# A change to a kernel

A Trainium2 kernel in raw Bass for eight cores. Each change is traced through the code before it is run; then its result is given, and at the end why.

## The inputs

The reference program's inputs, by name, type and shape, before any split over the cores:

~~~text
L0_attn_x: float32 [4, 512, 512]
L0_attn_Wqk_w: float32 [128, 512]
L0_attn_Wqk_b: float32 [128]
L0_attn_Wv_w: float32 [64, 512]
L0_attn_Wv_b: float32 [64]
L0_attn_Wo_w: float32 [512, 64]
L0_attn_Wo_b: float32 [512]
L0_ffn_base_W: float32 [512, 512]
L0_ffn_base_b: float32 [512]
L0_ffn_router_W: float32 [15, 512]
L0_ffn_router_b: float32 [15]
L0_ffn_A: float32 [8, 16, 512]
L0_ffn_B: float32 [8, 512, 16]
L0_ffn_expert_map: int32 [15]
L0_c: float32 [4, 512]
L0_wmod: float32 [512, 3072]
L1_attn_wq: float32 [512, 512]
L1_attn_wk: float32 [512, 128]
L1_attn_wv: float32 [512, 128]
L1_attn_wo: float32 [512, 512]
L1_ffn_W: float32 [512, 512]
L1_ffn_b: float32 [512]
L1_ffn_Wq: float32 [256, 512]
L1_ffn_Wk: float32 [256, 512]
L1_ffn_A: float32 [8, 16, 512]
L1_ffn_Bm: float32 [8, 512, 16]
L1_c: float32 [4, 512]
L1_wmod: float32 [512, 3072]
~~~

## The kernel

This version passes the check below. Parts that the changes do not touch are left out, as marked.

~~~python
import concourse.bass as bass
from concourse import mybir
from contextlib import ExitStack
F32 = mybir.dt.float32
F32R = mybir.dt.float32r
BF16 = mybir.dt.bfloat16
I32 = mybir.dt.int32
ALU = mybir.AluOpType
ACT = mybir.ActivationFunctionType
AX = mybir.AxisListType
CORES = 8
P = 128
D = 512
N = 512
TT = N // P
CH = D // P
OWN = P // 2
NQ = TT * OWN
UT = NQ // P
EPS = 1e-5
GATE_MIN = 0.25
NEG = -1e30
BIG = 3e38
NMAP = 15
E, R, DK = 8, 16, 32
LORA_SCALE0 = 2.0
RING = 2
H0, HD0 = 8, 8
KV, REP, HD1 = 8, 4, 16
STEPS = 4
BLK = 32
STACK = 3 * BLK
JW = 4
MAX_AT, MAX_STEP = STACK, 48
HALF = P // 2
HEADS1 = HALF // HD1
PAD = HALF - HD0
KW = [NQ - OWN * kt for kt in range(TT)]
KOFF = [REP * sum(KW[:kt]) for kt in range(TT)]
PRW = REP * sum(KW)
KM1 = [(0, 0, 1), (1, 0, 1), (0, 1, 1), (1, 1, 1), (2, 0, 2), (3, 0, 2)]
QM1 = [(k, pr, ts) for pr in range(2) for k in range(2) for ts in ((3,), (2,), (0, 1))]
UNITS0 = H0 * TT
LAG = 2
LATE = 2
BETWEEN0 = [(3, "mx", 1), (6, "mx", 2), (7, "gate", 0, 0), (11, "gate", 0, 1), (14, "mx", 3), (15, "mod", 0, 3),
            (19, "mod", 0, 4), (22, "mx", 4), (23, "mod", 1, 0)]
UNITS1 = KV * len(KM1)
BETWEEN1 = [(0, "q", 2), (1, "mx", 0, 1), (1, "q", 3), (4, "sk", 1, 2), (5, "sq", 2, 0), (6, "sq", 2, 1),
            (8, "mx", 1, 0), (9, "sk", 1, 3), (10, "mx", 1, 1), (11, "sq", 3, 0), (12, "sq", 3, 1), (20, "mx", 2, 0), (22, "mx", 2, 1), (32, "mx", 3, 0), (34, "mx", 3, 1)]
MOD_ORDER = [0, 1, 2, 5, 3, 4]
def job_table():
    table, jobs, reads_done = {}, {}, {}
    def add(job, bank, reads=1):
        n, r = jobs.get(bank, 0), reads_done.get(bank, 0)
        table[job] = (bank, n, r, r + reads)
        jobs[bank], reads_done[bank] = n + 1, r + reads
    add("mod0.0", "A"), add("mod0.1", "T")
    for c, bank in enumerate(("X0", "X1", "X2", "K0")):
# ... lines 60 to 62 left out
    for n in range(STEPS * 2 * TT):
        add(f"x0.{n}", f"X{n % 3}")
        add(f"e0.{n}", f"K{n % 2}")
    add("mx0.0", "T")
    for _, what, *which in BETWEEN0:
        add(f"mx0.{which[0]}" if what == "mx" else f"{what}{which[0]}.{which[1]}", "T")
    add("pv0.0", "A", 2), add("pv0.1", "K2", 2)
    add("mod1.1", "T"), add("gate1.0", "T")
    for q, bank in enumerate(("X1", "X2", "K0", "K1")):
        add(f"y0.{q}", bank)
    for c, bank in enumerate(("A", "K2", "X0", "X1")):
        add(f"t1.{c}", bank)
    add("ar0.0", "X2", 2), add("ar0.1", "K0", 2)
    for q, bank in enumerate(("K1", "K2", "A", "X0")):
# ... lines 77 to 79 left out
    for c, bank in enumerate(("X2", "K0", "X1", "K1")):
# ... lines 81 to 102 left out
def ahead0(unit):
    return min(UNITS0, 6 + 2 * (unit + 1), 13 + unit)
def ahead1(unit):
    return min(STEPS * len(QM1), 10 + 4 * (unit + 1), 12 + unit + unit // 2)
JOBS = job_table()
GATES = (2, 5)
MOD_JOBS = [f"gate{layer}.{GATES.index(kind)}" if kind in GATES else f"mod{layer}.{kind}"
            for layer in range(2) for kind in MOD_ORDER]
BANKS = ["X0", "X1", "X2", "K0", "K1", "K2", "T", "A"]
def build(nc, t):
    with ExitStack() as ctx:
        def sb(name, shape, dt=F32):
            return ctx.enter_context(nc.sbuf_tensor(name, shape, dt))
        def sem(name):
            return ctx.enter_context(nc.semaphore(name))
        x = sb("x", [P, TT, D])
        xq = sb("xq", [P, UT, D])
# ... lines 120 to 122 left out
        QS = sb("QS", [P, STEPS, REP // 2, TT, 2 * OWN], F32R)
        KS = sb("KS", [P, KV, N], F32R)
        PR = sb("PR", [P, 2, PRW])
        vals = sb("vals", [P, PAD + TT * KV * P])
        strips = vals[:, PAD:].rearrange("p (t h w) -> p t h w", t=TT, h=KV)
        oT0 = sb("oT0", [H0 * HD0 + 1, N])
        oT1 = sb("oT1", [P, REP, NQ])
        sums = sb("sums", [HALF, N])
# ... lines 131 to 141 left out
        wo1 = sb("wo1", [P, CH, D])
# ... lines 143 to 150 left out
        consts = sb("consts", [P, 9])
        head_rows0, head_rows1, max_rows, bqk = consts[:, 0:4], consts[:, 4:6], consts[:, 6:8], consts[:, 8:9]
        maskq = sb("maskq", [P, N])
        maskk_f = sb("maskk_f", [P, P])
        maskk = sb("maskk", [P, P], BF16)
        ident = sb("ident", [P, P])
        identb = sb("identb", [P, P], BF16)
        pick = sb("pick", [P, P // BLK, 7 * BLK], F32R)
        ones = sb("ones", [P, P])
        fours = sb("fours", [P, P])
        epscol = sb("epscol", [P, 1])
        half = sb("half", [P, 1])
        c_in = sb("c_in", [P, 2 * CH])
# ... lines 164 to 185 left out
        def max_column(buffer, odd, k, j):
            return max_parts[buffer][:, j:j + 1, 0, k, 1 + odd].bitcast(F32)
# ... lines 188 to 194 left out
        qp_lo = hTL[:, 0:2, :].rearrange("p c (g n) -> p (c g) n", g=2)
        qk_hi, qk_lo = hTR, hTL
        QSf = QS[:, :, :, :, :].rearrange("p g r (u t) n -> p (g r u) (t n)", u=2)
        h3R, h3L = QSf[:, 0:CH, :], QSf[:, CH:2 * CH, :]
        wQK, wA1 = wq1, wk1
        junk = [w[:, :, :].rearrange("p c n -> p (c n)") for w in (wqk0, war)]
        hw = oT1[:, 0:2, :].rearrange("p a (t n) -> p (a t) n", t=2)
        hwT = oT1[:, 2:4, :].rearrange("p a (t n) -> p (a t) n", t=2)
        ps = {k: ctx.enter_context(nc.psum_tensor(k, [P, 512], F32)) for k in BANKS}
        full = {k: sem(f"full_{k}") for k in BANKS}
        read = {k: sem(f"read_{k}") for k in BANKS}
        ld = {k: sem(f"ld_{k}") for k in ("c", "x0", "x1", "x2", "x3", "consts", "qkv0", "wo0", "ffn0", "wbase",
                                          "kvq1", "wo1", "w1", "wqk1", "a1", "b1", "bias1", "xq", "out")}
        ld_mod = [sem(f"ld_mod{n}") for n in range(RING)]
        ld_first = [[sem(f"ld_first{n}_{c}") for c in range(CH)] for n in range(RING)]
        s_mstep, s_msum = sem("mod_step"), sem("mod_summed")
        s_init = sem("init")
        s_const = sem("const")
        s_rows = sem("max_rows_set")
# ... lines 214 to 222 left out
        s_pv = sem("values_done")
# ... lines 224 to 226 left out
        def bank(job):
            return ps[JOBS[job][0]]
        def free(eng, job):
            b, _, r, _ = JOBS[job]
            if r:
                eng.wait_ge(read[b], r)
        def filled(eng, job):
            b, n, _, _ = JOBS[job]
            eng.wait_ge(full[b], n + 1)
        def drained(eng, job, short=0):
            b, _, _, r = JOBS[job]
            eng.wait_ge(read[b], r - short)
        def fill(job):
            return full[JOBS[job][0]]
        def drain(job):
            return read[JOBS[job][0]]
        LN_TILES = [TT, TT, TT, UT]
        LN_AT = [sum(LN_TILES[:p]) for p in range(4)]
        XN_TILES = [n - (p > 0) for p, n in enumerate(LN_TILES)]
        BY_PE = {1: (0, 2)}
        XN_AT = [sum(XN_TILES[:p]) for p in range(5)]
        HT_AT = {1: 0, 3: CH}
        def column_parts(u):
            return [slice(0, D // 2), slice(D // 2, D)] if u == UT - 1 else [slice(0, D)]
        block = ctx.enter_context(nc.Block())
        @block.sync
        def _(sp):
            def chunks(w):
                return w.rearrange("(c p) n -> p c n", p=P)
            def row_to_all(dst, v, s):
                sp.dma_start(dst, v.rearrange("(a n) -> a n", a=1).to_broadcast([P, v.shape[0]])).then_inc(s, 16)
            def load_mod(layer, i):
                n = 6 * layer + i
                kind = MOD_ORDER[i]
                if n < RING:
                    for c in range(CH):
                        sp.dma_start(wmod[:, n, c, :], t["wmod0"][c * P:(c + 1) * P, kind * D:(kind + 1) * D])\
                            .then_inc(ld_first[n][c], 16)
                    return
                sp.wait_ge(s_msum, n - RING + 1)
                sp.dma_start(wmod[:, n % RING, :, :], chunks(t[f"wmod{layer}"])[:, :, kind * D:(kind + 1) * D])\
                    .then_inc(ld_mod[n % RING], 16)
# ... lines 269 to 273 left out
            load_mod(0, 1)
            sp.dma_start(wqk0[:, :, :], chunks(t["wqk0"])).then_inc(ld["qkv0"], 16)
            sp.dma_start(wv0[:, :, :], chunks(t["wv0"])).then_inc(ld["qkv0"], 16)
            row_to_all(bv[:, :], t["bv0"], ld["qkv0"])
            load_mod(0, 2)
            sp.dma_start(wo0[:, :], t["wo0"]).then_inc(ld["wo0"], 16)
            load_mod(0, 3)
            sp.dma_start(wbase[:, :, :], chunks(t["wbase"])).then_inc(ld["wbase"], 16)
            load_mod(0, 4)
            load_mod(0, 5)
            sp.dma_start(war[:, :, :], chunks(t["war"])).then_inc(ld["ffn0"], 16)
            sp.dma_start(wB[:, :], t["wB0"]).then_inc(ld["ffn0"], 16)
            row_to_all(bias[:, :], t["bbase"], ld["ffn0"])
            row_to_all(brout[:, :], t["brout"], ld["ffn0"])
            row_to_all(emap[:, :], t["emap"], ld["ffn0"])
            sp.wait_ge(s_init, 1)
            sp.dma_start(maskq[:, N - P:N], t["maskq"]).then_inc(ld["consts"], 16)
            sp.dma_start(maskk_f[:, :], t["maskk"]).then_inc(ld["consts"], 16)
            for i in range(3):
                load_mod(1, i)
            sp.dma_start(wk1[:, :, :], chunks(t["wk1"])).then_inc(ld["kvq1"], 16)
            sp.dma_start(wq1[:, :, :], chunks(t["wq1"])).then_inc(ld["kvq1"], 16)
            sp.dma_start(wv1[:, :, :], chunks(t["wv1"])).then_inc(ld["kvq1"], 16)
            sp.dma_start(wo1[:, :, :], chunks(t["wo1"])).then_inc(ld["wo1"], 16)
            for i in range(3, 6):
                load_mod(1, i)
            sp.wait_ge(s_wlo, CH)
            sp.dma_start(wbase[:, :, :], chunks(t["wW1"])).then_inc(ld["w1"], 16)
            sp.wait_ge(s_bg, 1)
            row_to_all(bias[:, :], t["b1"], ld["bias1"])
            filled(sp, "y1.3")
            sp.dma_start(wB[:, :], t["wB1"]).then_inc(ld["b1"], 16)
            for q in range(TT):
                drained(sp, f"y1.{q}")
            for odd in range(2):
                sp.dma_start(xq[odd * OWN:(odd + 1) * OWN, :, :], x[0:OWN, odd::2, :]).then_inc(ld["xq"], 16)
            filled(sp, "q1.1")
            sp.dma_start(wQK[:, :, :], chunks(t["wQK1"])).then_inc(ld["wqk1"], 16)
            filled(sp, "k1")
            sp.dma_start(wA1[:, :, :], chunks(t["wA1"])).then_inc(ld["a1"], 16)
            for u in range(UT):
                parts = column_parts(u)
                for i, part in enumerate(parts):
                    drained(sp, f"y3.{u}", len(parts) - 1 - i)
                    sp.dma_start(t["out"][u * P:(u + 1) * P, part], xq[:, u, part]).then_inc(ld["out"], 16)
            sp.wait_ge(ld["out"], 16 * (UT + 1))
        @block.gpsimd
        def _(gp):
            gp.memset(maskq[:, :], 0.0).then_inc(s_init, 1)
            gp.memset(ident[:, :], 0.0).then_inc(s_init, 1)
            gp.memset(epscol[:, :], EPS).then_inc(s_init, 1)
            gp.memset(half[:, :], -0.5).then_inc(s_init, 1)
            gp.wait_ge(s_init, 4)
            gp.affine_select(out=ident[:, :], in_=ident[:, :], compare_op=ALU.not_equal, fill=1.0, base=0,
                             pattern=[[-1, P]], channel_multiplier=1).then_inc(s_init, 1)
            gp.memset(ones[:, :], 1.0).then_inc(s_init, 1)
            gp.memset(pick[:, :, :].bitcast(F32), 0.0).then_inc(s_init, 1)
            gp.memset(mpad[:, :, :].bitcast(F32), 0.0).then_inc(s_init, 1)
            gp.memset(vals[:, :], 0.0).then_inc(s_init, 1)
            gp.wait_ge(s_init, 9)
            gp.memset(strips[:, :, :, HALF:HALF + HD0], float(H0 * HD0) ** 0.5).then_inc(s_init, 1)
            def deviation(p, q):
                n = LN_AT[p] + q
                gp.wait_ge(s_stats, n + 1)
                gp.tensor_tensor(vareps[:, q:q + 1], mv[:, q, 1:2], epscol[:, :], ALU.add).then_inc(s_var, 1)
                gp.wait_ge(s_var, n + 1)
                gp.tensor_tensor(rstd[:, q:q + 1], vareps[:, q:q + 1], half[:, :], ALU.pow).then_inc(s_rstd, 1)
                if q == XN_TILES[p]:
                    return
                gp.wait_ge(s_rstd, n + 1)
                gp.tensor_scalar(shifts[:, q:q + 1], mv[:, q, 0:1], rstd[:, q:q + 1], -1.0, ALU.mult, ALU.mult).then_inc(s_shift, 1)
            def bounded_gate(layer, which):
                job, n = f"gate{layer}.{which}", 2 * layer + which
                g = gate[:, which, :]
                drained(gp, job)
                gp.tensor_scalar(gsign[:, :], g, 0.0, 0.5, ALU.is_ge, ALU.subtract).then_inc(s_gstep, 1)
                gp.wait_ge(s_gstep, 3 * n + 1)
                gp.tensor_tensor(g, g, gsign[:, :], ALU.mult).then_inc(s_gstep, 1)
                gp.wait_ge(s_gstep, 3 * n + 2)
                gp.tensor_scalar(g, g, 2 * GATE_MIN, None, ALU.max).then_inc(s_gstep, 1)
                gp.wait_ge(s_gstep, 3 * n + 3)
                gp.tensor_tensor(g, g, gsign[:, :], ALU.mult).then_inc(s_gate, 1)
                gp.wait_ge(s_gate, n + 1)
            def gated(w, which, s):
                gp.tensor_tensor(w, w, gate[0:w.shape[0], which, :], ALU.mult).then_inc(s, 1)
            def gated_bias():
                gp.tensor_tensor(gbias[:, :], bias[:, :], gate[:, 1, :], ALU.mult).then_inc(s_bg, 1)
            def split(w, hi, lo, made, s_hi, s_lo):
                for c in range(CH):
                    gp.tensor_copy(hi[:, c, :], w[:, c, :]).then_inc(s_hi, 1)
                for c in range(CH):
                    gp.wait_ge(s_hi, made + c + 1)
                    gp.tensor_tensor(lo[:, c, :], w[:, c, :], hi[:, c, :].bitcast(F32), ALU.subtract).then_inc(s_lo, 1)
            gp.wait_ge(s_init, 10)
            for q in range(TT):
                deviation(0, q)
# ... lines 370 to 377 left out
            gp.wait_ge(s_wg, CH)
            split(wbase, w_hi, w_lo, 0, s_whi, s_wlo)
            gated(wB[:, :], 1, s_wg)
            gated_bias()
            for q in range(TT):
                deviation(1, q)
            gp.memset(strips[:, :, :, HALF:HALF + HD1], 1.0).then_inc(s_init, 1)
            def low_parts(p, lo, hi, src):
                for c in range(CH):
                    gp.wait_ge(s_hhi, HT_AT[p] + c + 1)
                    gp.tensor_tensor(lo[:, c, :], src[:, c, :], hi[:, c, :].bitcast(F32), ALU.subtract).then_inc(s_hlo, 1)
            low_parts(1, hTL, hTR, hT)
            gp.wait_ge(s_bg, 1)
# ... lines 391 to 397 left out
            bounded_gate(1, 1)
            gp.wait_ge(ld["wo1"], 16)
            for c in range(CH):
                gated(wo1[:, c, :], 0, s_wog)
            gp.wait_ge(ld["w1"], 16)
            for c in range(CH):
                gated(wbase[:, c, :], 1, s_wg)
            gp.wait_ge(s_wg, 2 * CH + 1)
            drained(gp, "y1.3")
            split(wbase, w_hi, w_lo, CH, s_whi, s_wlo)
            gp.wait_ge(ld["b1"], 16)
            gated(wB[:, :], 1, s_wg)
            gp.wait_ge(ld["bias1"], 16)
            gated_bias()
            gp.wait_ge(ld["wqk1"], 16)
            filled(gp, f"sq1.{STEPS - 1}.1")
            split(wQK, qk_hi, qk_lo, 0, s_qkhi, s_qklo)
# ... lines 415 to 420 left out
            for u in range(UT):
                gp.tensor_tensor(xq[:, u, :], xq[:, u, :], gbias[:, :], ALU.add).then_inc(s_xb, 1)
        def between(table, unit, modulation, gate_sum, maxima, queries=None, key_stack=None, query_stack=None):
            for at, what, *which in table:
                if at == unit:
                    {"mod": modulation, "gate": gate_sum, "mx": maxima, "q": queries, "sk": key_stack, "sq": query_stack}[what](*which)
        def modulated_scale(layer, p):
            kind = 3 * (p % 2)
            return modc[:, layer, kind, :], modc[:, layer, kind + 1, :]
        def scale_made(eng, p):
            for kind in (3 * (p % 2), 3 * (p % 2) + 1):
                drained(eng, f"mod{p // 2}.{kind}")
        @block.scalar
        def _(act):
            def modulation(layer, kind):
                job = f"mod{layer}.{kind}"
                filled(act, job)
                act.activation(modc[:, layer, kind, :], bank(job)[:, 0:CH], ACT.Identity, bias=ones[:, 0:1] if kind % 3 else 0.0)\
                    .then_inc(drain(job), 1)
            def gate_sum(layer, which):
                job = f"gate{layer}.{which}"
                filled(act, job)
                if layer:
                    act.wait_ge((s_wog, s_bg)[which], 1)
                act.activation(gate[:, which, :], bank(job)[:, :], ACT.Copy).then_inc(drain(job), 1)
            def modulated(p, c):
                shift, scale = modulated_scale(p // 2, p)
                scale_made(act, p)
                filled(act, f"t{p}.{c}")
                act.activation(hT[:, c, :], bank(f"t{p}.{c}")[:, :], ACT.Identity,
                               scale=scale[:, c:c + 1], bias=shift[:, c:c + 1]).then_inc(drain(f"t{p}.{c}"), 1)
            def normalised(p, tokens):
                for q in range(LN_TILES[p]):
                    if q in BY_PE.get(p, ()):
                        job = f"y{p - 1}.{q}"
                        act.wait_ge(s_bn, LN_AT[p] + q + 1)
                        copy(tokens[:, q, :], job, bank(job)[:, :])
                    if q == XN_TILES[p]:
                        break
                    if q in BY_PE.get(p, ()):
                        drained(act, job)
                    act.wait_ge(s_shift, XN_AT[p] + q + 1)
                    act.activation(xn[:, q, :], tokens[:, q, :], ACT.Identity, scale=rstd[:, q:q + 1], bias=shifts[:, q:q + 1])\
                        .then_inc(s_xn, 1)
            def copy(dst, job, src):
                act.activation(dst, src, ACT.Copy).then_inc(drain(job), 1)
            def key_stack(layer, job, heads, rows):
                for h in heads:
                    act.activation(KS[0:STACK, h, :], bank(job)[0:STACK, :], ACT.Identity,
                                   scale=rows[0:STACK, h % rows.shape[1]:h % rows.shape[1] + 1]).then_inc(drain(job), 1)
            act.wait_ge(ld["c"], 16)
            act.activation(c_e[:, :], c_in[:, :], ACT.Exp, scale=-1.0).then_inc(s_silu_e, 1)
# ... lines 473 to 482 left out
            filled(act, "qk0")
            act.activation(part_hi, bank("qk0")[:, :], ACT.Identity, bias=bqk).then_inc(drain("qk0"), 1)
            filled(act, "sk0.0")
            key_stack(0, "sk0.0", range(4), head_rows0)
# ... lines 487 to 489 left out
            for s in (2, 3):
                copy(QS0[0:STACK, s, :], "sq0.1", bank("sq0.1")[0:STACK, :])
            def maxima0(i):
                job, s = f"mx0.{i}", max(i - 1, 0)
                filled(act, job)
                copy(QS0[STACK:P, s, :], job, bank(job)[STACK:P, :])
            maxima0(0)
            for u in range(UNITS0):
                h, kt = u // TT, u % TT
                if kt == 0 and h >= 2:
                    act.wait_ge(s_pv, h - 1)
                filled(act, f"e0.{u}")
                act.activation(PR[:, h % 2, kt * N:(kt + 1) * N], bank(f"e0.{u}")[:, :], ACT.Exp).then_inc(drain(f"e0.{u}"), 1)
                between(BETWEEN0, u, modulation, gate_sum, maxima0)
            normalised(1, x)
            modulation(1, 1)
            for c in (0, 2):
                modulated(1, c)
            gate_sum(1, 0)
            act.wait_ge(s_lg, 1)
            act.activation(lg[:, :, 0:NMAP], lg[:, :, 0:NMAP], ACT.Exp).then_inc(s_ex, 1)
# ... lines 511 to 518 left out
            def queries_high(i):
                filled(act, f"q1.{i}")
                copy(qp_hi[:, 2 * i:2 * i + 2, :], f"q1.{i}", bank(f"q1.{i}")[:, :].rearrange("p (g n) -> p g n", g=2))
            def queries(g):
                if g % 2:
                    queries_high(g // 2)
            def key_stack1(layer, g):
                filled(act, f"sk1.{g}")
                key_stack(1, f"sk1.{g}", (2 * g, 2 * g + 1), head_rows1)
            def query_stack1(g, i):
                job = f"sq1.{g}.{i}"
                filled(act, job)
                copy(QS[0:STACK, g, i, :, :].rearrange("p t (a n) -> p t a n", a=2), job,
                     bank(job)[0:STACK, :].rearrange("p (a t n) -> p t a n", a=2, t=TT))
# ... lines 533 to 540 left out
            def maxima1(g, pr):
                job = f"mx1.{g}.{pr}"
                filled(act, job)
                copy(QS[STACK:P, g, pr, :, :].rearrange("p t n -> p (t n)"), job, bank(job)[STACK:P, :])
            maxima1(0, 0)
            for u in range(UNITS1):
                kh = u // len(KM1)
                kt, pr, n_pr = KM1[u % len(KM1)]
                if u % len(KM1) == 0 and kh >= 2:
                    before = kh - 2
                    if before % HEADS1 == HEADS1 - 1:
                        for bank_pr in range(2):
                            filled(act, f"pv1.{before // HEADS1}.{bank_pr}")
                    else:
                        act.wait_ge(s_pv, H0 - LATE + 1 + before - before // HEADS1)
                filled(act, f"e1.{u}")
                o, w = KOFF[kt] + pr * 2 * KW[kt], n_pr * 2 * KW[kt]
                act.activation(PR[:, kh % 2, o:o + w], bank(f"e1.{u}")[:, 0:w], ACT.Exp, scale=HD1 ** -0.5)\
                    .then_inc(drain(f"e1.{u}"), 1)
                between(BETWEEN1, u, modulation, gate_sum, maxima1, queries, key_stack1, query_stack1)
            def modulated3(c):
                shift, scale = modulated_scale(1, 3)
                scale_made(act, 3)
                job = f"t3.{c % 2}"
                filled(act, job)
                act.activation(hT[:, c, 0:NQ], bank(job)[:, (c // 2) * NQ:(c // 2 + 1) * NQ], ACT.Identity,
                               scale=scale[:, c:c + 1], bias=shift[:, c:c + 1]).then_inc(drain(job), 1)
            modulation(1, 4)
            act.wait_ge(ld["xq"], 32)
            normalised(3, xq)
            modulation(1, 3)
# ... lines 572 to 576 left out
            act.wait_ge(s_lg, 2)
            act.activation(lg[:, 0:UT, 0:E], lg[:, 0:UT, 0:E], ACT.Exp, scale=float(DK) ** -0.5).then_inc(s_ex, 1)
            filled(act, "w3")
            copy(hwT[:, 0:UT, :].rearrange("p t n -> p (t n)"), "w3", bank("w3")[:, 0:UT * P])
        @block.vector
        def _(dve):
            steps = [0]
            def step(ins):
                ins.then_inc(s_step, 1)
                steps[0] += 1
                dve.wait_ge(s_step, steps[0])
            def statistics(p, q, src):
                n = LN_AT[p] + q
                dve.bn_stats(st[:, q, :], src).then_inc(s_bn, 1)
                dve.wait_ge(s_bn, n + 1)
                dve.bn_aggr(mv[:, q, :], st[:, q, :]).then_inc(s_stats, 1)
            def residual(dst, job):
                filled(dve, job)
                dve.tensor_tensor(dst, dst, bank(job)[:, :], ALU.add).then_inc(drain(job), 1)
            def norm(p, tokens, jobs):
                for q in range(LN_TILES[p]):
                    src = tokens[:, q, :]
                    if q in BY_PE.get(p, ()):
                        filled(dve, jobs[q])
                        src = bank(jobs[q])[:, :]
                    elif jobs:
                        if p == 2:
                            dve.wait_ge(s_xb, q + 1)
                        residual(tokens[:, q, :], jobs[q])
                        drained(dve, jobs[q])
                    else:
                        dve.wait_ge(ld[f"x{q}"], 16)
                    statistics(p, q, src)
                if q < XN_TILES[p]:
                    return
                dve.wait_ge(s_rstd, LN_AT[p] + q + 1)
                dve.tensor_scalar(xn[:, q, :], tokens[:, q, :], mv[:, q, 0:1], rstd[:, q:q + 1], ALU.subtract, ALU.mult)\
                    .then_inc(s_xn_last, 1)
            def modulated(p, c, src, dst, job):
                shift, scale = modulated_scale(p // 2, p)
                scale_made(dve, p)
                filled(dve, job)
                dve.tensor_scalar(dst, src, scale[:, c:c + 1], shift[:, c:c + 1], ALU.mult, ALU.add).then_inc(drain(job), 1)
            def maxima_split(n, buffer, odd, heads, before):
                if before:
                    filled(dve, before)
                v = max_parts[buffer]
                dve.tensor_reduce(v[:, :, 0, heads, 0], v[:, :, 0, heads, 1 + odd:2 + odd].bitcast(F32), AX.X, ALU.max,
                                  negate=True).then_inc(s_mhi, 1)
                dve.wait_ge(s_mhi, n + 1)
                dve.tensor_reduce(v[:, :, 1, heads, 0].bitcast(F32), v[:, :, 0, heads, 0:2 + odd:1 + odd].bitcast(F32), AX.X, ALU.add,
                                  negate=True).then_inc(s_mlo, 1)
# ... lines 629 to 643 left out
            def modulation(layer, kind):
                for c in range(CH):
                    mod_part(layer, kind, c)
# ... lines 647 to 668 left out
            def query_rows0(s):
                dve.tensor_copy(QS0[0:STACK, s, :], bank("sq0.0")[0:STACK, :]).then_inc(drain("sq0.0"), 1)
            query_rows0(0)
            query_rows0(1)
# ... lines 673 to 675 left out
            for n in range(UNITS0):
# ... lines 677 to 679 left out
                dve.tensor_reduce(max_column(s % 2, 0, k, qt), bank(job)[:, :], AX.X, ALU.max)\
                    .then_inc(drain(job), 1)
                if n == TT + 1:
                    filled(dve, "v0")
                    dve.wait_ge(s_init, 10)
                    dve.tensor_tensor(strips[:, :, :, 0:HD0], bank("v0")[:, 0:TT * H0 * HD0].rearrange("p (t h d) -> p t h d", t=TT, h=H0),
                                      bv[:, None, :].rearrange("p a (h d) -> p a h d", h=H0).to_broadcast([P, TT, H0, HD0]), ALU.add)\
                        .then_inc(drain("v0"), 1)
                if n == TT - 1 or n % (2 * TT) == 2 * TT - 1:
                    for last in range(n - 2, n + 1):
# ... lines 690 to 700 left out
            dve.tensor_copy(maskk[:, :], maskk_f[:, :]).then_inc(s_const, 1)
            dve.wait_ge(ld["ffn0"], 16 * 5)
            step(dve.tensor_copy(emapf[:, :], emap[:, :]))
            for e in range(E):
                ins = dve.tensor_scalar(onehot[:, e, :], emapf[:, :], float(e), LORA_SCALE0, ALU.is_equal, ALU.mult)
            step(ins)
            for j in range(2):
                job, half = f"pv0.{j}", slice(j * N // 2, (j + 1) * N // 2)
                filled(dve, job)
                dve.reciprocal(sums[:, half], bank(job)[HALF:P, 0:N // 2]).then_inc(drain(job), 1)
                drained(dve, job, 1)
                dve.tensor_tensor(oT0[0:HALF, half], bank(job)[0:HALF, 0:N // 2], sums[:, half], ALU.mult).then_inc(drain(job), 1)
            norm(1, x, [f"y0.{q}" for q in range(TT)])
            for c in (1, 3):
                modulated(1, c, bank(f"t1.{c}")[:, :], hT[:, c, :], f"t1.{c}")
            for c in range(CH):
                drained(dve, f"t1.{c}")
                dve.tensor_copy(hTR[:, c, :], hT[:, c, :]).then_inc(s_hhi, 1)
            ar = [bank(f"ar0.{j}")[:, 0:2 * (E * R + NMAP)].rearrange("p (j n) -> p j n", j=2) for j in range(2)]
            for j in range(2):
                filled(dve, f"ar0.{j}")
                dve.tensor_tensor(lg[:, 2 * j:2 * j + 2, 0:NMAP], ar[j][:, :, E * R:],
                                  brout[:, None, :].to_broadcast([P, 2, NMAP]), ALU.add).then_inc(drain(f"ar0.{j}"), 1)
            for j in range(2):
                drained(dve, f"ar0.{j}", 1)
# ... lines 726 to 733 left out
            step(ins)
            dve.reciprocal(lrec[:, :], lsum[:, :]).then_inc(s_step, 1)
            steps[0] += 1
            for q in range(TT):
# ... lines 738 to 744 left out
            for q in range(TT):
# ... lines 746 to 749 left out
                if q % 2:
                    ins.then_inc(drain(f"ar0.{q // 2}"), 1)
            modulation(1, 5)
            norm(2, x, [f"y1.{q}" for q in range(TT)])
            for c in (1, 3):
                modulated(2, c, bank(f"t2.{c}")[:, :], hT[:, c, :], f"t2.{c}")
            def low_part(job, lo, hi):
                filled(dve, job)
                drained(dve, job, 1)
                src = bank(job)[:, :] if job == "k1" else bank(job)[:, :].rearrange("p (g n) -> p g n", g=2)
                dve.tensor_tensor(lo, src, hi.bitcast(F32), ALU.subtract).then_inc(drain(job), 1)
# ... lines 761 to 838 left out
        def _(pe):
            def modulation(layer, kind):
                job = f"mod{layer}.{kind}"
                n = MOD_JOBS.index(job)
                pe.wait_ge(s_msum, n + 1)
                free(pe, job)
                for m in range(CH):
                    mm = pe.matmul(bank(job)[:, m:m + 1], wsum[:, n % 2, m * P:(m + 1) * P], ones[:, 0:1], start=True, stop=True)
                mm.then_inc(fill(job), 1)
            def gate_sum(layer, which):
                job = f"gate{layer}.{which}"
                n = MOD_JOBS.index(job)
                pe.wait_ge(s_msum, n + 1)
                free(pe, job)
                pe.matmul(bank(job)[:, :], fours[:, :], wsum[:, n % 2, :], start=True, stop=True).then_inc(fill(job), 1)
            IDLE = {0: ("v0", (0, 1, 1, 0)), 1: ("ar0.0", (3, 2, 2, 0)), 2: ("k1", (0, 0, 0, 3))}
            def tile_normalised(p, q):
                if q < XN_TILES[p]:
                    pe.wait_ge(s_xn, XN_AT[p] + q + 1)
                else:
                    pe.wait_ge(s_xn_last, p)
            def keep_clock(job, products):
                free(pe, job)
                for _ in range(products):
                    pe.matmul(bank(job)[:, 0:P], ident[:, :], ident[:, :], start=True, stop=True)
# ... lines 864 to 876 left out
            def stack_high(cols, at_hi, rows, hi):
                pe.matmul(cols, pick[:, rows // BLK, at_hi * BLK:at_hi * BLK + STACK], hi, start=True, stop=False)
            def stack_low(cols, at_lo, rows, lo):
                return pe.matmul(cols, pick[:, rows // BLK, at_lo * BLK:at_lo * BLK + STACK], lo, start=False, stop=True)
            def stack(cols, at_hi, at_lo, rows, hi, lo):
                stack_high(cols, at_hi, rows, hi)
                return stack_low(cols, at_lo, rows, lo)
            Q_HI, Q_LO, K_HI, K_LO = 0, 2, 4, 3
            def query_stack0(s):
                job = f"sq0.{s}"
                free(pe, job)
                stack(bank(job)[0:STACK, :], Q_HI, Q_LO, s * BLK, part_hi, part_lo).then_inc(fill(job), 1)
            def key_stack(layer, s):
                job = f"sk{layer}.{s}"
                free(pe, job)
                first = H0 * HD0 if layer == 0 else 0
                stack(bank(job)[0:STACK, :], K_HI, K_LO, first + s * BLK, part_hi, part_lo).then_inc(fill(job), 1)
            def query_stack1(g, i):
                job = f"sq1.{g}.{i}"
                free(pe, job)
                drained(pe, f"q1.{g // 2}")
                for r in (2 * i, 2 * i + 1):
                    mm = stack(bank(job)[0:STACK, (r % 2) * NQ:(r % 2 + 1) * NQ], Q_HI, Q_LO, r * BLK,
                               qp_hi[:, g, :], qp_lo[:, g, :])
                mm.then_inc(fill(job), 1)
            def query_major0(n):
                h, qt = n // TT, n % TT
                job = f"x0.{n}"
                if qt == 0:
                    drained(pe, f"sk0.{h // 4}", 3 - h % 4)
                    drained(pe, f"sq0.{h // 4}", 1 - h % 4 // 2)
                free(pe, job)
                pe.matmul(bank(job)[:, :], QS0[0:STACK, h // 2, qt * P:(qt + 1) * P], KS[0:STACK, h, :],
                          start=True, stop=True).then_inc(fill(job), 1)
            def maxima_turned0(i):
                job, s = f"mx0.{i}", max(i - 1, 0)
                pe.wait_ge(s_mlo, i + 1)
                free(pe, job)
                for qt in range(TT):
                    mm = pe.transpose(bank(job)[:, qt * P:(qt + 1) * P], mpad[:, s % 2, qt * JW:qt * JW + P].bitcast(F32),
                                      ident[:, :])
                mm.then_inc(fill(job), 1)
            def key_major0(n):
                h, kt = n // TT, n % TT
                job = f"e0.{n}"
                if n % (2 * TT) == 0 or n == TT:
                    drained(pe, f"mx0.{h // 2 + 1 if n else 0}")
                free(pe, job)
                pe.matmul(bank(job)[:, :], KS[:, h, kt * P:(kt + 1) * P], QS0[:, h // 2, :], start=True, stop=True)\
                    .then_inc(fill(job), 1)
            def values0(h, kt, halves):
                if h == 0 and kt == 0:
                    drained(pe, "v0")
                drained(pe, f"e0.{h * TT + kt}")
                at = PAD + (kt * H0 + h) * P - h * HD0
                for j in halves:
                    job = f"pv0.{j}"
                    if h == 0 and kt == 0:
                        free(pe, job)
                    o = kt * N + j * N // 2
                    mm = pe.matmul(bank(job)[:, 0:N // 2], vals[:, at:at + P], PR[:, h % 2, o:o + N // 2],
                                   start=(h == 0 and kt == 0), stop=(h == H0 - 1 and kt == TT - 1))
                    if h == H0 - 1 and kt == TT - 1:
                        mm.then_inc(fill(job), 1)
                if h < H0 - LATE and kt == TT - 1:
                    mm.then_inc(s_pv, 1)
            pe.wait_ge(s_init, 8)
            pe.wait_ge(s_fours, 1)
            keep_clock("v0", 12)
            turned(0)
            modulation(0, 0)
            modulation(0, 1)
# ... lines 949 to 955 left out
            def value_block0(kt):
                w = H0 * HD0
                if kt == 0:
                    free(pe, "v0")
                for c in range(CH):
                    mm = pe.matmul(bank("v0")[:, kt * w:(kt + 1) * w], hT[:, c, kt * P:(kt + 1) * P], wv0[:, c, :],
                                   start=(c == 0), stop=(c == CH - 1))
                if kt == TT - 1:
                    mm.then_inc(fill("v0"), 1)
# ... lines 965 to 983 left out
            maxima_turned0(0)
            pe.wait_ge(s_rows, 2)
            for u in range(UNITS0):
                key_major0(u)
                for n in range(ahead0(u - 1), ahead0(u)):
                    query_major0(n)
                if u >= LAG:
                    h, kt = (u - LAG) // TT, (u - LAG) % TT
                    values0(h, kt, (0, 1) if h < H0 - LATE else (0,))
                between(BETWEEN0, u, modulation, gate_sum, maxima_turned0)
            for kt in range(TT - LAG, TT):
                values0(H0 - 1, kt, (0,))
            for h in range(H0 - LATE, H0):
                for kt in range(TT):
                    values0(h, kt, (1,))
            pe.wait_ge(s_wog, 1)
            for q in range(TT):
                job = f"y0.{q}"
                free(pe, job)
                if q in BY_PE[1]:
                    pe.matmul(bank(job)[:, :], ident[:, :], x[:, q, :], start=True, stop=False)
                drained(pe, f"pv0.{2 * q // TT}")
                pe.matmul(bank(job)[:, :], oT0[:, q * P:(q + 1) * P], wo0[:, :], start=q not in BY_PE[1], stop=True)\
                    .then_inc(fill(job), 1)
            def wide_high(dst, tokens, hi, wh, wl):
                for c in range(CH):
                    pe.matmul(dst, hi[:, c, tokens], wh[:, c, :], start=(c == 0), stop=False)
                    pe.matmul(dst, hi[:, c, tokens], wl[:, c, :], start=False, stop=False)
            def wide_low(dst, tokens, lo, wh, last):
                for c in range(CH):
                    mm = pe.matmul(dst, lo[:, c, tokens], wh[:, c, :], start=False, stop=(last and c == CH - 1))
                return mm
# ... lines 1016 to 1034 left out
            def low_rank0(q):
                pe.matmul(bank(f"y1.{q}")[:, :], hwT[:, q, :], wB[:, :], start=False, stop=True).then_inc(fill(f"y1.{q}"), 1)
# ... lines 1037 to 1063 left out
            def queries1(g):
                job = f"q1.{g // 2}"
                if g % 2 == 0:
                    free(pe, job)
                for c in range(CH):
                    mm = pe.matmul(bank(job)[:, (g % 2) * NQ:(g % 2 + 1) * NQ].rearrange("p (t n) -> p t n", t=TT),
                                   wq1[:, c, g * P:(g + 1) * P], own[c], start=(c == 0), stop=(c == CH - 1))
                if g % 2:
                    mm.then_inc(fill(job), 1)
            def value_block1(kt):
                if kt == 0:
                    free(pe, "v1")
                for c in range(CH):
                    mm = pe.matmul(bank("v1")[:, kt * P:(kt + 1) * P], hT[:, c, kt * P:(kt + 1) * P], wv1[:, c, :],
                                   start=(c == 0), stop=(c == CH - 1))
                if kt == TT - 1:
                    mm.then_inc(fill("v1"), 1)
# ... lines 1081 to 1105 left out
            def maxima_turned1(g, pr):
                job = f"mx1.{g}.{pr}"
                pe.wait_ge(s_mlo, STEPS + 1 + 2 * g + pr + 1)
                free(pe, job)
                for tq in range(TT):
                    mm = pe.transpose(bank(job)[:, tq * P:(tq + 1) * P], mpad[:, pr, tq * JW:tq * JW + P].bitcast(F32), ident[:, :])
                mm.then_inc(fill(job), 1)
            def key_major1(n):
                g, kh = n // nk, n // len(KM1)
                kt, pr, n_pr = KM1[n % len(KM1)]
                job = f"e1.{n}"
                if n % nk in (0, 2):
                    drained(pe, f"mx1.{g}.{pr}")
                free(pe, job)
                dst = bank(job)[:, 0:n_pr * 2 * KW[kt]].rearrange("p (r t n) -> p r t n", r=n_pr, n=2 * OWN)
                pe.matmul(dst, KS[:, kh, kt * P:(kt + 1) * P], QS[:, g, pr:pr + n_pr, kt:TT, :], start=True, stop=False)
                pe.matmul(dst[:, :, 0, :], identb[:, :], maskk[:, None, :].to_broadcast([P, n_pr, 2 * OWN]),
                          start=False, stop=True).then_inc(fill(job), 1)
# ... lines 1124 to 1215 left out
            for u in range(UT):
                wide_low(bank(f"s{u}")[:, :], slice(u * P, (u + 1) * P), h3L, qk_hi, True).then_inc(fill(f"s{u}"), 1)
            pe.wait_ge(s_whi, 2 * CH)
            pe.wait_ge(s_wlo, 2 * CH)
# ... lines 1220 to 1233 left out
def kernel(**inputs):
# ... lines 1235 to 1243 left out
    row = np.arange(P)[:, None]
    in_block = row % BLK
    stacked = row < STACK
    head_rows0 = stacked & (in_block // HD0 == np.arange(4)[None, :])
    head_rows1 = stacked & (in_block // HD1 == np.arange(2)[None, :])
    max_rows = (row >= STACK) & (row < STACK + JW) & (row % 2 == np.arange(2)[None, :])
    shared = {
        "wmod0": g["L0_wmod"], "wmod1": g["L1_wmod"],
        "wqk0": wqk.T, "wv0": g["L0_attn_Wv_w"].T, "bv0": g["L0_attn_Wv_b"],
        "wo0": np.concatenate([g["L0_attn_Wo_w"].T, g["L0_attn_Wo_b"][None, :]], axis=0),
        "wbase": g["L0_ffn_base_W"].T, "bbase": g["L0_ffn_base_b"],
        "war": np.concatenate([g["L0_ffn_A"].reshape(E * R, D).T, g["L0_ffn_router_W"].T], axis=1),
        "brout": g["L0_ffn_router_b"],
        "wB0": g["L0_ffn_B"].transpose(0, 2, 1).reshape(E * R, D),
# ... lines 1258 to 1280 left out
    for name, a in per_core[0].items():
        t[name[3:]] = nc.dram_tensor(name, a.shape, mb.dt.from_np(a.dtype), kind="ExternalInput").ap()
    t["out"] = nc.dram_tensor("out", (NQ, D), F32, kind="ExternalOutput").ap()
    build(nc, t)
    r = run_bass_kernel_spmd(nc, per_core, core_ids=list(range(CORES)))
    halves = [r.results[core]["out"].reshape(TT, OWN, D) for core in range(CORES)]
    samples = [np.stack([halves[2 * b], halves[2 * b + 1]], axis=1).reshape(N, D) for b in range(CORES // 2)]
    return np.stack(samples, axis=0)
~~~

## The check

Each version is built for the chip and then run in the instruction-level simulator with its race detector on. The run must end, and the outputs must be finite and agree with the reference within bounds. A version can fail by a data race, a semaphore race, a deadlock, NaN or inf, wrong values, a read of memory that it has not written, or a refusal by the build. The simulator fills memory that was never written with NaN and refuses most reads of bytes that still belong to an earlier tile.

## Change 1, to the kernel above

~~~diff
--- before.py
+++ after.py
@@ -43,8 +43,14 @@
 UNITS0 = H0 * TT
 LAG = 2
 LATE = 2
+COL = P // 4
+GROUP0 = 3
+SUM0 = GROUP0 * HD0
+BANKS0 = -(-H0 // GROUP0)
+GATHER = (BANKS0 - 1) * SUM0
 BETWEEN0 = [(3, "mx", 1), (6, "mx", 2), (7, "gate", 0, 0), (11, "gate", 0, 1), (14, "mx", 3), (15, "mod", 0, 3),
             (19, "mod", 0, 4), (22, "mx", 4), (23, "mod", 1, 0)]
+RAW0 = {TT * GROUP0 * (b + 1) + LAG + 1: b for b in range(BANKS0 - 1)}
 UNITS1 = KV * len(KM1)
 BETWEEN1 = [(0, "q", 2), (1, "mx", 0, 1), (1, "q", 3), (4, "sk", 1, 2), (5, "sq", 2, 0), (6, "sq", 2, 1),
             (8, "mx", 1, 0), (9, "sk", 1, 3), (10, "mx", 1, 1), (11, "sq", 3, 0), (12, "sq", 3, 1), (20, "mx", 2, 0), (22, "mx", 2, 1), (32, "mx", 3, 0), (34, "mx", 3, 1)]
@@ -66,7 +72,7 @@
     add("mx0.0", "T")
     for _, what, *which in BETWEEN0:
         add(f"mx0.{which[0]}" if what == "mx" else f"{what}{which[0]}.{which[1]}", "T")
-    add("pv0.0", "A", 2), add("pv0.1", "K2", 2)
+    add("pv0.0", "A"), add("pv0.1", "K2"), add("pv0.2", "A"), add("o0", "K2", 4)
     add("mod1.1", "T"), add("gate1.0", "T")
     for q, bank in enumerate(("X1", "X2", "K0", "K1")):
         add(f"y0.{q}", bank)
@@ -154,6 +160,7 @@
         maskk_f = sb("maskk_f", [P, P])
         maskk = sb("maskk", [P, P], BF16)
         ident = sb("ident", [P, P])
+        gather = sb("gather", [P, GATHER + P])
         identb = sb("identb", [P, P], BF16)
         pick = sb("pick", [P, P // BLK, 7 * BLK], F32R)
         ones = sb("ones", [P, P])
@@ -198,13 +205,14 @@
         h3R, h3L = QSf[:, 0:CH, :], QSf[:, CH:2 * CH, :]
         wQK, wA1 = wq1, wk1
         junk = [w[:, :, :].rearrange("p c n -> p (c n)") for w in (wqk0, war)]
+        raw0 = oT1[:, :, :].rearrange("p (b r) n -> p b (r n)", b=2)
         hw = oT1[:, 0:2, :].rearrange("p a (t n) -> p (a t) n", t=2)
         hwT = oT1[:, 2:4, :].rearrange("p a (t n) -> p (a t) n", t=2)
         ps = {k: ctx.enter_context(nc.psum_tensor(k, [P, 512], F32)) for k in BANKS}
         full = {k: sem(f"full_{k}") for k in BANKS}
         read = {k: sem(f"read_{k}") for k in BANKS}
         ld = {k: sem(f"ld_{k}") for k in ("c", "x0", "x1", "x2", "x3", "consts", "qkv0", "wo0", "ffn0", "wbase",
-                                          "kvq1", "wo1", "w1", "wqk1", "a1", "b1", "bias1", "xq", "out")}
+                                          "kvq1", "gather", "wo1", "w1", "wqk1", "a1", "b1", "bias1", "xq", "out")}
         ld_mod = [sem(f"ld_mod{n}") for n in range(RING)]
         ld_first = [[sem(f"ld_first{n}_{c}") for c in range(CH)] for n in range(RING)]
         s_mstep, s_msum = sem("mod_step"), sem("mod_summed")
@@ -277,6 +285,7 @@
             row_to_all(bv[:, :], t["bv0"], ld["qkv0"])
             load_mod(0, 2)
             sp.dma_start(wo0[:, :], t["wo0"]).then_inc(ld["wo0"], 16)
+            sp.dma_start(gather[:, :], t["gather"]).then_inc(ld["gather"], 16)
             load_mod(0, 3)
             sp.dma_start(wbase[:, :, :], chunks(t["wbase"])).then_inc(ld["wbase"], 16)
             load_mod(0, 4)
@@ -331,7 +340,10 @@
             gp.memset(mpad[:, :, :].bitcast(F32), 0.0).then_inc(s_init, 1)
             gp.memset(vals[:, :], 0.0).then_inc(s_init, 1)
             gp.wait_ge(s_init, 9)
-            gp.memset(strips[:, :, :, HALF:HALF + HD0], float(H0 * HD0) ** 0.5).then_inc(s_init, 1)
+            for j in range(GROUP0):
+                at = SUM0 + j - j * HD0
+                ins = gp.memset(strips[:, :, j::GROUP0, at:at + 1], float(H0 * HD0) ** 0.5)
+            ins.then_inc(s_init, 1)
             def deviation(p, q):
                 n = LN_AT[p] + q
                 gp.wait_ge(s_stats, n + 1)
@@ -381,6 +393,7 @@
             gated_bias()
             for q in range(TT):
                 deviation(1, q)
+            gp.memset(strips[:, :, :, HD1:COL], 0.0)
             gp.memset(strips[:, :, :, HALF:HALF + HD1], 1.0).then_inc(s_init, 1)
             def low_parts(p, lo, hi, src):
                 for c in range(CH):
@@ -493,6 +506,9 @@
                 job, s = f"mx0.{i}", max(i - 1, 0)
                 filled(act, job)
                 copy(QS0[STACK:P, s, :], job, bank(job)[STACK:P, :])
+            def raw_copied0(b):
+                act.wait_ge(s_pv, min(GROUP0 * (b + 1), H0))
+                copy(raw0[:, b % 2, :], f"pv0.{b}", bank(f"pv0.{b}")[:, :])
             maxima0(0)
             for u in range(UNITS0):
                 h, kt = u // TT, u % TT
@@ -501,6 +517,9 @@
                 filled(act, f"e0.{u}")
                 act.activation(PR[:, h % 2, kt * N:(kt + 1) * N], bank(f"e0.{u}")[:, :], ACT.Exp).then_inc(drain(f"e0.{u}"), 1)
                 between(BETWEEN0, u, modulation, gate_sum, maxima0)
+                if u in RAW0:
+                    raw_copied0(RAW0[u])
+            raw_copied0(BANKS0 - 1)
             normalised(1, x)
             modulation(1, 1)
             for c in (0, 2):
@@ -552,7 +571,7 @@
                         for bank_pr in range(2):
                             filled(act, f"pv1.{before // HEADS1}.{bank_pr}")
                     else:
-                        act.wait_ge(s_pv, H0 - LATE + 1 + before - before // HEADS1)
+                        act.wait_ge(s_pv, H0 + 1 + before - before // HEADS1)
                 filled(act, f"e1.{u}")
                 o, w = KOFF[kt] + pr * 2 * KW[kt], n_pr * 2 * KW[kt]
                 act.activation(PR[:, kh % 2, o:o + w], bank(f"e1.{u}")[:, 0:w], ACT.Exp, scale=HD1 ** -0.5)\
@@ -704,12 +723,12 @@
             for e in range(E):
                 ins = dve.tensor_scalar(onehot[:, e, :], emapf[:, :], float(e), LORA_SCALE0, ALU.is_equal, ALU.mult)
             step(ins)
+            filled(dve, "o0")
             for j in range(2):
-                job, half = f"pv0.{j}", slice(j * N // 2, (j + 1) * N // 2)
-                filled(dve, job)
-                dve.reciprocal(sums[:, half], bank(job)[HALF:P, 0:N // 2]).then_inc(drain(job), 1)
-                drained(dve, job, 1)
-                dve.tensor_tensor(oT0[0:HALF, half], bank(job)[0:HALF, 0:N // 2], sums[:, half], ALU.mult).then_inc(drain(job), 1)
+                half = slice(j * N // 2, (j + 1) * N // 2)
+                dve.reciprocal(sums[:, half], bank("o0")[HALF:P, half]).then_inc(drain("o0"), 1)
+                drained(dve, "o0", 3 - 2 * j)
+                dve.tensor_tensor(oT0[0:HALF, half], bank("o0")[0:HALF, half], sums[:, half], ALU.mult).then_inc(drain("o0"), 1)
             norm(1, x, [f"y0.{q}" for q in range(TT)])
             for c in (1, 3):
                 modulated(1, c, bank(f"t1.{c}")[:, :], hT[:, c, :], f"t1.{c}")
@@ -924,22 +943,28 @@
                 free(pe, job)
                 pe.matmul(bank(job)[:, :], KS[:, h, kt * P:(kt + 1) * P], QS0[:, h // 2, :], start=True, stop=True)\
                     .then_inc(fill(job), 1)
-            def values0(h, kt, halves):
-                if h == 0 and kt == 0:
+            def values0(h):
+                b, j = h // GROUP0, h % GROUP0
+                job = f"pv0.{b}"
+                if h == 0:
                     drained(pe, "v0")
-                drained(pe, f"e0.{h * TT + kt}")
-                at = PAD + (kt * H0 + h) * P - h * HD0
-                for j in halves:
-                    job = f"pv0.{j}"
-                    if h == 0 and kt == 0:
-                        free(pe, job)
-                    o = kt * N + j * N // 2
-                    mm = pe.matmul(bank(job)[:, 0:N // 2], vals[:, at:at + P], PR[:, h % 2, o:o + N // 2],
-                                   start=(h == 0 and kt == 0), stop=(h == H0 - 1 and kt == TT - 1))
-                    if h == H0 - 1 and kt == TT - 1:
-                        mm.then_inc(fill(job), 1)
-                if h < H0 - LATE and kt == TT - 1:
-                    mm.then_inc(s_pv, 1)
+                if j == 0:
+                    free(pe, job)
+                for kt in range(TT):
+                    drained(pe, f"e0.{h * TT + kt}")
+                    at = PAD + (kt * H0 + h) * P - j * HD0
+                    mm = pe.matmul(bank(job)[kt * COL:(kt + 1) * COL, :], vals[:, at:at + COL], PR[:, h % 2, kt * N:(kt + 1) * N],
+                                   start=(j == 0), stop=(j == GROUP0 - 1 or h == H0 - 1))
+                mm.then_inc(s_pv, 1)
+            def gathered0(b):
+                if b == 0:
+                    pe.wait_ge(ld["gather"], 16)
+                    free(pe, "o0")
+                drained(pe, f"pv0.{b}")
+                at = GATHER - b * SUM0
+                mm = pe.matmul(bank("o0")[:, :], gather[:, at:at + P], raw0[:, b % 2, :], start=(b == 0), stop=(b == BANKS0 - 1))
+                if b == BANKS0 - 1:
+                    mm.then_inc(fill("o0"), 1)
             pe.wait_ge(s_init, 8)
             pe.wait_ge(s_fours, 1)
             keep_clock("v0", 12)
@@ -987,22 +1012,21 @@
                 key_major0(u)
                 for n in range(ahead0(u - 1), ahead0(u)):
                     query_major0(n)
-                if u >= LAG:
-                    h, kt = (u - LAG) // TT, (u - LAG) % TT
-                    values0(h, kt, (0, 1) if h < H0 - LATE else (0,))
+                if u >= TT and u % TT == LAG - 1:
+                    values0(u // TT - 1)
+                if u == UNITS0 - 2:
+                    for b in range(BANKS0 - 1):
+                        gathered0(b)
                 between(BETWEEN0, u, modulation, gate_sum, maxima_turned0)
-            for kt in range(TT - LAG, TT):
-                values0(H0 - 1, kt, (0,))
-            for h in range(H0 - LATE, H0):
-                for kt in range(TT):
-                    values0(h, kt, (1,))
+            values0(H0 - 1)
+            gathered0(BANKS0 - 1)
             pe.wait_ge(s_wog, 1)
             for q in range(TT):
                 job = f"y0.{q}"
                 free(pe, job)
                 if q in BY_PE[1]:
                     pe.matmul(bank(job)[:, :], ident[:, :], x[:, q, :], start=True, stop=False)
-                drained(pe, f"pv0.{2 * q // TT}")
+                drained(pe, "o0", 2 - 2 * (2 * q // TT))
                 pe.matmul(bank(job)[:, :], oT0[:, q * P:(q + 1) * P], wo0[:, :], start=q not in BY_PE[1], stop=True)\
                     .then_inc(fill(job), 1)
             def wide_high(dst, tokens, hi, wh, wl):
@@ -1247,7 +1271,12 @@
     head_rows0 = stacked & (in_block // HD0 == np.arange(4)[None, :])
     head_rows1 = stacked & (in_block // HD1 == np.arange(2)[None, :])
     max_rows = (row >= STACK) & (row < STACK + JW) & (row % 2 == np.arange(2)[None, :])
+    column, lane = row % COL, np.arange(GATHER + P)[None, :] - GATHER
+    summed_value = (column < SUM0) & (lane == column)
+    summed_weight = (column >= SUM0) & (column < SUM0 + GROUP0) & (lane >= HALF) & ((lane - HALF) // HD0 == column - SUM0)
+    gather = (summed_value | summed_weight).astype(np.float32)
     shared = {
+        "gather": gather,
         "wmod0": g["L0_wmod"], "wmod1": g["L1_wmod"],
         "wqk0": wqk.T, "wv0": g["L0_attn_Wv_w"].T, "bv0": g["L0_attn_Wv_b"],
         "wo0": np.concatenate([g["L0_attn_Wo_w"].T, g["L0_attn_Wo_b"][None, :]], axis=0),
~~~

### Trace

1. The diff, hunk by hunk.
 - Constants: COL 32, GROUP0 3, SUM0 24, BANKS0 3, GATHER 48, RAW0 {15: 0, 27: 1}.
 - `job_table`: pv0.0 on A, pv0.1 on K2 and pv0.2 on A with one read each; o0 on K2 with four.
 - New SBUF `gather` [P, 176]; new view `raw0` over `oT1`; new semaphore `ld["gather"]` and its DMA on the SP queue.
 - GpSimd: the layer 0 sum columns move to 24, 17 and 10; a zero memset of columns 16:32 is added before layer 1.
 - ACT: `raw_copied0`, called after units 15 and 27 and after the loop; the layer 1 `s_pv` base becomes H0.
 - DVE: `reciprocal` and `tensor_tensor` now take bank o0.
 - PE: `values0` per head on 32-partition column tiles; `gathered0`; y0 waits on o0.
 - Host: the `gather` matrix and its input.

2. Is the sum column right? With j = h % 3, `at = PAD + (kt * H0 + h) * P - j * HD0` begins the window 8j columns before the strip. Values land at columns 8j to 8j+7. The memset puts the weight at strip column 24 - 7j, so it lands at window column 24 + j. For j = 2 that is strip column 10, window column 26, inside 32. Columns left of the strip belong to the previous strip's zero tail or to PAD. The smallest `at` is 56. The three memsets touch disjoint columns and miss 0:8, which DVE writes after `dve.wait_ge(s_init, 10)`. Only the last one increments, so `s_init` still reaches 10.

3. Is accumulation sound? For kt = 0..3 the output is `bank(job)[kt * COL:(kt + 1) * COL, :]`, one quadrant each, with `start=(j == 0)`. The Trainium skill's PSUM page says a first matmul clears the written bits of its bank over the quadrants it writes. So the start for kt = 1 leaves quadrant 0 alone, and heads j = 1 and 2 add in their own quadrant. One row of 512 fp32 fills exactly one 2 KiB bank.

4. Does the gather matrix undo this? For b = 0, `at` is 48 and output m equals the lane: columns 0 to 23 go to m 0 to 23, weight columns 24 to 26 to m 64 to 87. For b = 1, `at` is 24, so m = lane + 24: values at 24 to 47, weights at 88 to 111. For b = 2, `at` is 0: values at 48 to 63, weights at 112 to 127; columns 16 to 23 of that group hold zeros and reach m 64 to 71, adding nothing. All four kt blocks are summed. The layout is right.

5. Can `raw0[:, 0, :]` be overwritten early? `raw_copied0(2)` waits for `s_pv` 8, given by `values0(7)`. That is issued after `gathered0(0)` at u = 30, and the skill's TensorE page says matmuls complete in program order. Closed by `act.wait_ge(s_pv, min(GROUP0 * (b + 1), H0))`.

6. Do the unit loops stall? `values0(h)` runs at u = 4h + 5: head 2 at 13, head 5 at 25, head 6 at 29. ACT copies pv0.0 after unit 15 with `s_pv` 3, and pv0.1 after unit 27 with 6. At u = 29 `free(pe, "pv0.2")` needs pv0.0's read, which is available. At u = 30 `free(pe, "o0")` needs pv0.1's read, also available, since units up to 27 have already been produced. For PR reuse at head h, ACT waits for h - 1, which heads 0..h-2 give. No cycle here.

7. What do the fill counts say? `add` does `n, r = jobs.get(bank, 0), ...`, `table[job] = (bank, n, r, r + reads)`, `jobs[bank] = n + 1`. Every added job therefore occupies a number on its bank, and `filled` does `eng.wait_ge(full[b], n + 1)`. It assumes that every earlier job on that bank incremented `full` once. The removed `values0` had `mm.then_inc(fill(job), 1)` at the last head and kt, keeping that rule for pv0.0 and pv0.1. The new one ends only with `mm.then_inc(s_pv, 1)`. No printed line now increments `full` for pv0.0, pv0.1 or pv0.2.

8. Who waits on those numbers? Let K2 have had c jobs before pv0.1. Then pv0.1 has n = c and o0 has n = c + 1. `filled(dve, "o0")` waits for `full[K2]` >= c + 2. After the c earlier fills, K2 receives nothing for pv0.1, and then one from `mm.then_inc(fill("o0"), 1)` in `gathered0(2)`. That makes c + 1. The wait is one short.

9. Could another increment make up the shortage? Parts of `job_table` are left out, but `add` is printed and the diff leaves the unprinted part alone. The passing version waited on `filled(dve, "pv0.1")` at c + 1 and was released by pv0.1's own fill; a spare earlier fill would have released that read too soon. The next K2 job in the printed order is t1.1, filled by PE in layer 0's second norm. PE first meets y0: `drained(pe, "o0", 2 - 2 * (2 * q // TT))`, which for q = 0 needs two of o0's four reads. Those reads come only from DVE's reciprocal and product, which stand behind `filled(dve, "o0")`. For q = 0 the identity product is issued, then PE stops.

10. Do the others move on? ACT finishes `raw_copied0(2)`, then `normalised(1, x)` for q = 0 waits for `s_bn`, which DVE gives in `norm(1, ...)` after the stuck wait. GpSimd's `deviation(1, 0)` waits for `s_stats`, also from DVE. SP cannot increment `full`. The cycle is closed: DVE waits for a K2 fill, and PE, which alone fills K2, waits for DVE.

11. Remaining places, briefly. `gather` is loaded under `ld["gather"]` and waited for by `pe.wait_ge(ld["gather"], 16)`. It adds 704 bytes per partition; the total cannot be formed. The unincremented memset of columns 16:32 sits after `deviation(1, q)`, which follows y0 and so the layer 0 reads of `vals`; the later readers in `values1` are left out. The A count is two fills short as well, so t1.0 would hang next. The layer 1 `s_pv` base of 8 matches eight head increments.

12. Weighing. Layout, PSUM accumulation, buffer reuse and the `s_pv` counts close. The fill accounting of step 8 does not: DVE waits for one more K2 fill than PE makes, on every schedule, before any layer 0 output. No race, wrong value or build refusal appears ahead of it. The forecast is a hang at `filled(dve, "o0")`, with PE held at `drained(pe, "o0", 2)`.

Verdict before the run: it deadlocks (chance of passing: 4 in 100).

### Result

The version deadlocked.

~~~text
DeadlockException: Deadlock detected!
simulate(): machine quiescent with 34 timeline(s) still parked — deadlock:
  core 0 I-103: parked on SemWait { wait: SyncWait { sync_type: semaphore, id: 147, ant_name: Some("mod_summed"), wait_mode: sem_ge_imm, wait_value: Some(10), wait_reg: None }, receive_overhead_ns: 0 }
  core 0 I-1787: parked on SemWait { wait: SyncWait { sync_type: semaphore, id: 113, ant_name: Some("read_K2"), wait_mode: sem_ge_imm, wait_value: Some(4), wait_reg: None }, receive_overhead_ns: 29 }
  core 0 I-212: parked on SemWait { wait: SyncWait { sync_type: semaphore, id: 165, ant_name: Some("stats"), wait_mode: sem_ge_imm, wait_value: Some(5), wait_reg: None }, receive_overhead_ns: 35 }
[cut]
~~~

## Trying a fix

Steps 7 to 10 found this. "read_K2" 4 is PE's wait for two reads of `o0` before y0.0; "stats" 5 is `deviation(1, 0)`; "mod_summed" 10 is SP's `load_mod(1, 5)`. DVE's own line is cut. Three missing fills, on A and K2, must be supplied while `s_pv` stays per head.

~~~diff
--- before.py
+++ after.py
@@ -956,4 +956,6 @@
                     mm = pe.matmul(bank(job)[kt * COL:(kt + 1) * COL, :], vals[:, at:at + COL], PR[:, h % 2, kt * N:(kt + 1) * N],
                                    start=(j == 0), stop=(j == GROUP0 - 1 or h == H0 - 1))
+                    if kt == 0 and (j == GROUP0 - 1 or h == H0 - 1):
+                        mm.then_inc(fill(job), 1)
                 mm.then_inc(s_pv, 1)
             def gathered0(b):
~~~

Heads 2, 5 and 7 now add one fill each, so A gains two and K2 one before o0. The kt 0 product carries the count and the kt 3 product keeps `s_pv`, so no instruction has two increments. The early fill releases nobody: ACT reads these banks on `s_pv`, which follows all four products. The risk left is code hidden by the hang, above all the unincremented memset of columns 16:32 and its left-out readers in layer 1. Chance of passing: 82 in 100.

The patched version passed the check.

The run confirms that one counted fill per pv0 job ends the hang and that nothing behind it fails the check; the patched version was not run on a chip. The patch cures the fault and adds no wait. It gives up one meaning: a pv0 fill now comes with the closing head's kt 0 product, so `filled` on such a job would not show its bank complete. Its readers use `s_pv`.

## Why change 1 failed

The rule is in the code: `add` numbers every job on a bank and `filled` waits for `n + 1`, so each numbered job owes its bank's `full` one increment. Before the change, `mm.then_inc(fill(job), 1)` at the last head and kt paid it for pv0.0 and pv0.1. A chip would hang too (not run): the Trainium skill's hang page lists unsatisfiable semaphore waits as a cause.

The trace in hindsight. Steps 7 and 8 decided it and hold. The result settles step 8's open c as far as reads go: one K2 read before pv0.1. Step 11's second shortage, two fills on A, follows from the same lines; the patched version fills pv0.0 and pv0.2 as well, so it does not have it. That version leaves step 2's uncounted memsets and step 11's memset of columns 16:32 as they were, and it passed. Step 9's filling of t1.1 and step 11's `values1` readers rest on left-out lines.

To carry over. When a change moves a job's completion signal to another semaphore, check that every job still numbered in the bank's table increments that bank's `full` once. If signals move back, recount the totals awaited on the other semaphore as well.
